# Tail of the layer reordered: last shared-expert group moved out of the final MoE trip and interleaved with the output mix, new banks and buffers for the final adds

A Trainium2 kernel in raw Bass, reviewed for correctness before it was run.

## The reference

~~~python
import numpy as np
import jax
import jax.numpy as jnp
def _softmax(x, axis=-1):
    return jax.nn.softmax(x, axis=axis)
def _gelu(x):
    return jax.nn.gelu(x, approximate=True)
def _silu(x):
    return jax.nn.silu(x)
def _sigmoid(x):
    return jax.nn.sigmoid(x)
def _layernorm(x, axis=-1, eps=1e-05):
    m = jnp.mean(x, axis=axis, keepdims=True)
    v = jnp.var(x, axis=axis, keepdims=True)
    return (x - m) / jnp.sqrt(v + eps)
def _scatter_add(tgt, idx, src, axis=0):
    return tgt.at[idx].add(src)
def _segment_sum(src, seg, n):
    return jax.ops.segment_sum(src, seg, n)
kernel_name = 'mk_prb_d1_jaxref_r8_0ba156'
def setup_inputs(seed: int=0):
    np.random.seed(seed)
    _w = jnp.asarray
    def _L0_attn_setup():
        import jax, jax.numpy as jnp
        import numpy as np
        B, S, D = (4, 512, 256)
        IDENTITY_WEIGHT = 0.5
        ROT_DIM = D // 2
        def _layernorm(x, gamma, beta, eps=1e-05):
            mu = jnp.mean(x, axis=-1, keepdims=True)
            var = jnp.var(x, axis=-1, keepdims=True)
            return (x - mu) * jax.lax.rsqrt(var + eps) * gamma + beta
        def _rotary(t, rot_dim, theta=10000.0):
            seq = t.shape[-2]
            inv_freq = 1.0 / theta ** (jnp.arange(0, rot_dim, 2, dtype=jnp.float32) / rot_dim)
            freqs = jnp.arange(seq, dtype=jnp.float32)[:, None] * inv_freq[None, :]
            freqs = jnp.repeat(freqs, 2, axis=-1)
            cos, sin = (jnp.cos(freqs), jnp.sin(freqs))
            t_rot, t_pass = (t[..., :rot_dim], t[..., rot_dim:])
            x1, x2 = (t_rot[..., 0::2], t_rot[..., 1::2])
            rot_half = jnp.stack([-x2, x1], axis=-1).reshape(t_rot.shape)
            return jnp.concatenate([t_rot * cos + rot_half * sin, t_pass], axis=-1)
        def _cos_sim(x):
            return x / jnp.linalg.norm(x, axis=-1, keepdims=True)
        key = jax.random.key(seed)
        ks = jax.random.split(key, 3)
        scale = 0.02
        return {'X': jax.random.normal(ks[0], (B, S, D), jnp.float32), 'W_in': jax.random.normal(ks[1], (D, 3 * D), jnp.float32) * scale, 'b_in': jnp.zeros((3 * D,), jnp.float32), 'W_out': jax.random.normal(ks[2], (D, D), jnp.float32) * scale, 'b_out': jnp.zeros((D,), jnp.float32), 'gamma': jnp.ones((D,), jnp.float32), 'beta': jnp.zeros((D,), jnp.float32)}
    _L0_attn_in = _L0_attn_setup()
    def _L0_ffn_setup():
        import jax, jax.numpy as jnp
        import numpy as np
        B, S, H = (1, 256, 256)
        E, K, I = (16, 4, 176)
        IS = 352
        CAP = 128
        key = jax.random.key(seed)
        ks = jax.random.split(key, 8)
        sc = 0.02
        return {'hidden_states': jax.random.normal(ks[0], (B, S, H), jnp.float32), 'gate_w': jax.random.normal(ks[1], (E, H), jnp.float32) * sc, 'w_gate': jax.random.normal(ks[2], (E, H, I), jnp.float32) * sc, 'w_up': jax.random.normal(ks[3], (E, H, I), jnp.float32) * sc, 'w_down': jax.random.normal(ks[4], (E, I, H), jnp.float32) * sc, 'sw_gate': jax.random.normal(ks[5], (H, IS), jnp.float32) * sc, 'sw_up': jax.random.normal(ks[6], (H, IS), jnp.float32) * sc, 'sw_down': jax.random.normal(ks[7], (IS, H), jnp.float32) * sc}
    _L0_ffn_in = _L0_ffn_setup()
    _d = {'L0_attn_X': _L0_attn_in['X'], 'L0_attn_W_in': _L0_attn_in['W_in'], 'L0_attn_b_in': _L0_attn_in['b_in'], 'L0_attn_W_out': _L0_attn_in['W_out'], 'L0_attn_b_out': _L0_attn_in['b_out'], 'L0_attn_gamma': _L0_attn_in['gamma'], 'L0_attn_beta': _L0_attn_in['beta'], 'L0_ffn_gate_w': _L0_ffn_in['gate_w'], 'L0_ffn_w_gate': _L0_ffn_in['w_gate'], 'L0_ffn_w_up': _L0_ffn_in['w_up'], 'L0_ffn_w_down': _L0_ffn_in['w_down'], 'L0_ffn_sw_gate': _L0_ffn_in['sw_gate'], 'L0_ffn_sw_up': _L0_ffn_in['sw_up'], 'L0_ffn_sw_down': _L0_ffn_in['sw_down']}
    _x0 = _d['L0_attn_X']
    _d['L0_attn_X'] = jax.random.normal(jax.random.fold_in(jax.random.key(seed), 1), (2, 1024, 256), dtype=_x0.dtype)
    del _x0
    return _d
def reference(L0_attn_X, L0_attn_W_in, L0_attn_b_in, L0_attn_W_out, L0_attn_b_out, L0_attn_gamma, L0_attn_beta, L0_ffn_gate_w, L0_ffn_w_gate, L0_ffn_w_up, L0_ffn_w_down, L0_ffn_sw_gate, L0_ffn_sw_up, L0_ffn_sw_down):
    def _L0_attn_ref(X, W_in, b_in, W_out, b_out, gamma, beta):
        import jax, jax.numpy as jnp
        import numpy as np
        B, S, D = (4, 512, 256)
        IDENTITY_WEIGHT = 0.5
        ROT_DIM = D // 2
        def _layernorm(x, gamma, beta, eps=1e-05):
            mu = jnp.mean(x, axis=-1, keepdims=True)
            var = jnp.var(x, axis=-1, keepdims=True)
            return (x - mu) * jax.lax.rsqrt(var + eps) * gamma + beta
        def _rotary(t, rot_dim, theta=10000.0):
            seq = t.shape[-2]
            inv_freq = 1.0 / theta ** (jnp.arange(0, rot_dim, 2, dtype=jnp.float32) / rot_dim)
            freqs = jnp.arange(seq, dtype=jnp.float32)[:, None] * inv_freq[None, :]
            freqs = jnp.repeat(freqs, 2, axis=-1)
            cos, sin = (jnp.cos(freqs), jnp.sin(freqs))
            t_rot, t_pass = (t[..., :rot_dim], t[..., rot_dim:])
            x1, x2 = (t_rot[..., 0::2], t_rot[..., 1::2])
            rot_half = jnp.stack([-x2, x1], axis=-1).reshape(t_rot.shape)
            return jnp.concatenate([t_rot * cos + rot_half * sin, t_pass], axis=-1)
        def _cos_sim(x):
            return x / jnp.linalg.norm(x, axis=-1, keepdims=True)
        Xn = _layernorm(X, gamma, beta)
        QKV = Xn @ W_in + b_in
        Q, K, V = jnp.split(QKV, 3, axis=-1)
        K = _rotary(K, ROT_DIM)
        V = _rotary(V, ROT_DIM)
        A = jnp.sum(_cos_sim(K) * _cos_sim(V), axis=-2)
        A = (1.0 - IDENTITY_WEIGHT) * A + IDENTITY_WEIGHT
        Y = A[:, None, :] * Q
        Y = Y @ W_out + b_out
        return Y + X
    def _L0_ffn_ref(hidden_states, gate_w, w_gate, w_up, w_down, sw_gate, sw_up, sw_down):
        import jax, jax.numpy as jnp
        import numpy as np
        B, S, H = (1, 256, 256)
        E, K, I = (16, 4, 176)
        IS = 352
        CAP = 128
        b, s, h = hidden_states.shape
        x = hidden_states.reshape(-1, h)
        T = x.shape[0]
        scores = jax.nn.softmax(x @ gate_w.T, axis=-1)
        topk_w, topk_i = jax.lax.top_k(scores, K)
        topk_w = topk_w / (topk_w.sum(-1, keepdims=True) + 1e-20)
        flat_i = topk_i.reshape(-1)
        flat_w = topk_w.reshape(-1)
        order = jnp.argsort(flat_i)
        se = flat_i[order]
        counts = jax.ops.segment_sum(jnp.ones_like(flat_i), flat_i, num_segments=E)
        starts = jnp.cumsum(counts) - counts
        rank = jnp.arange(T * K) - starts[se]
        tok = order // K
        slot = jnp.where(rank < CAP, rank, CAP)
        buf = jnp.full((E, CAP + 1), T, dtype=jnp.int32).at[se, slot].set(tok)[:, :CAP]
        wbuf = jnp.zeros((E, CAP + 1), x.dtype).at[se, slot].set(flat_w[order])[:, :CAP]
        xpad = jnp.concatenate([x, jnp.zeros((1, h), x.dtype)], axis=0)
        xg = xpad[buf]
        gact = jax.nn.silu(jnp.einsum('ech,ehi->eci', xg, w_gate))
        mid = gact * jnp.einsum('ech,ehi->eci', xg, w_up)
        eout = jnp.einsum('eci,eih->ech', mid, w_down) * wbuf[..., None]
        y = jnp.zeros((T + 1, h), x.dtype).at[buf.reshape(-1)].add(eout.reshape(-1, h))[:T]
        shared = jax.nn.silu(x @ sw_gate) * (x @ sw_up) @ sw_down
        return (y + shared).reshape(b, s, h)
    x = L0_attn_X
    xn = _layernorm(x, axis=-1)
    x = x + _L0_attn_ref(xn, L0_attn_W_in, L0_attn_b_in, L0_attn_W_out, L0_attn_b_out, L0_attn_gamma, L0_attn_beta) + _L0_ffn_ref(xn, L0_ffn_gate_w, L0_ffn_w_gate, L0_ffn_w_up, L0_ffn_w_down, L0_ffn_sw_gate, L0_ffn_sw_up, L0_ffn_sw_down)
    return x
_drawn_inputs = setup_inputs
def setup_inputs(seed=0):
    import zlib
    import numpy as np
    out = dict(_drawn_inputs(seed))
    spreads = {'L0_attn_b_in': (0.0, 0.623),
     'L0_attn_b_out': (0.0, 0.518),
     'L0_attn_gamma': (1.0, 0.6),
     'L0_attn_beta': (0.0, 2.0)}
    factors = {'L0_ffn_gate_w': 8.0,
     'L0_ffn_w_gate': 8.0,
     'L0_ffn_w_up': 8.0,
     'L0_ffn_w_down': 8.0,
     'L0_ffn_sw_gate': 5.763,
     'L0_ffn_sw_up': 5.702,
     'L0_ffn_sw_down': 5.69}
    for name, (base, spread) in spreads.items():
        noise = np.random.default_rng([zlib.crc32(name.encode()), seed]).standard_normal(out[name].shape)
        drawn = base * np.exp(spread * noise) if base else spread * noise
        out[name] = jnp.asarray(drawn.astype(out[name].dtype))
    for name, factor in factors.items():
        out[name] = (out[name] * factor).astype(out[name].dtype)
    return out
~~~

## The kernel before

This version passed the check below.

Parts that the change does not touch are left out, as marked.

~~~python
from contextlib import ExitStack
import concourse.bass as bass
from concourse import mybir
P = 128
TOKENS, D, BATCH = 2048, 256, 2
TILES = TOKENS // P
G = 4
GROUPS = TILES // G
GROUPS_B = GROUPS // BATCH
TILES_B = TILES // BATCH
DC = D // P
ROT = D // 2
HALF = ROT // 2
E, TOP, CAP = 16, 4, 128
I = 176
I2 = I - P
UP2 = 64
GU = 2 * P + UP2 + I2
IS = 352
SC = [P, P, IS - 2 * P]
ROW = D + E
SLOT_A, SLOT_B = 8, 16
EPS = 1e-5
GAP_PAIR = (0, 4, 0)
UNIT_BANK = (4, 5, 6, 7, 0, 1, 2, 3)
F32 = mybir.dt.float32
F32R = mybir.dt.float32r
F16 = mybir.dt.float16
I32 = mybir.dt.int32
U32 = mybir.dt.uint32
ALU = mybir.AluOpType
ACT = mybir.ActivationFunctionType
AX = mybir.AxisListType
C_ID = 0
C_TRI = C_ID + P
C_EXP = C_TRI + P
C_ASEL = C_EXP + E
C_I16 = C_ASEL + SLOT_A
C_TOK = C_I16 + E
C_SPARE = C_TOK + TILES
C_ROW = C_SPARE + 1
C_ALL = C_ROW + 2
def layer(nc, x, w_in, bias, wq_t, w_out, gb, w_gu, w_dn, sw_g, sw_u, sw_d,
          trig, consts, out):
    ctx = ExitStack()
    with ctx:
        def sb(name, shape, dt=F32):
            return ctx.enter_context(nc.sbuf_tensor(name, shape, dt))
        def sem(name):
            return ctx.enter_context(nc.semaphore(name))
        def sems(name, n):
            return [sem(f"{name}{i}") for i in range(n)]
        rows = nc.dram_tensor("rows", (TOKENS + CAP, ROW), F32, kind="Internal").ap()
        ysum = nc.dram_tensor("ysum", (TOKENS + CAP, D), F32, kind="Internal").ap()
# ... lines 55 to 129 left out
        idx_g, idx_s = sb("idx_g", [P, G], I32), sb("idx_s", [P, G], I32)
        xg = sb("xg", [P, G, ROW])
        sw_flat = wgu[:, :, :, :].rearrange("p j c n -> p (j c n)")
        swg = sw_flat[:, 0:DC * IS].rearrange("p (c n) -> p c n", c=DC)
        swu = sw_flat[:, DC * IS:2 * DC * IS].rearrange("p (c n) -> p c n", c=DC)
        swd = sw_flat[:, 2 * DC * IS:2 * DC * IS + 3 * D].rearrange("p (c n) -> p c n", c=3)
        ph_flat = ph[:, :, :].rearrange("p j n -> p (j n)")
        xgt = ph_flat[:, 0:2 * DC * P].rearrange("p (k c n) -> p k c n", k=2, c=DC)
        sil = ph_flat[:, 2 * DC * P:4 * DC * P].rearrange("p (k c n) -> p k c n", k=2, c=2)
        mid = junk2[:, :, :].rearrange("p k (c n) -> p k c n", c=2)
        eo = kv[:, :, :].rearrange("p k (j n) -> p (k j) n", n=D)
        sg, smid = sb("sg", [P, 2, G * P]), sb("smid", [P, 2, G * P])
        yin = [b[:, :, :].rearrange("p k (j n) -> p (k j) n", n=D) for b in (sg, smid)]
        smid_s = sb("smid_s", [P, 3, 2, G * P], F32R)
        bank = [ctx.enter_context(nc.psum_tensor(f"bank{i}", [P, 512], F32)) for i in range(8)]
        def f(ap):
            return ap.bitcast(F32)
        x_in = sems("x_in", GROUPS)
        ib_in = sems("ib_in", 2)
        pool_passed, dve_passed, sp_passed = sem("pool_passed"), sem("dve_passed"), sem("sp_passed")
        cst_in, wi_in, trg_in, mix_in, sw_in = (sem(n) for n in ("cst_in", "wi_in", "trg_in", "mix_in", "sw_in"))
        ew_in = sems("ew_in", G)
        ones_set, prep_chain, prep_done, act_prep = sem("ones_set"), sem("prep_chain"), sem("prep_done"), sem("act_prep")
        pool_prep, a_pool, pe_prep = sem("pool_prep"), sem("a_pool"), sem("pe_prep")
        v2_chain, v2_ready, s2_ready, i3_chain = sem("v2_chain"), sem("v2_ready"), sem("s2_ready"), sem("i3_chain")
# ... lines 155 to 164 left out
        m_done, m_hi, m_lo, c_done, c3_done, mix_pe = (sem(n) for n in ("m_done", "m_hi", "m_lo", "c_done", "c3_done", "mix_pe"))
        r_chain, lm_done, exp_done, wd_done, wd_saved = (sem(n) for n in ("r_chain", "lm_done", "exp_done", "wd_done", "wd_saved"))
        mask_done, rank_done, onehot_done, oa_done, table_done, spread_done, slot_done, idx_done = (
            sem(n) for n in ("mask_done", "rank_done", "onehot_done", "oa_done", "table_done", "spread_done", "slot_done", "idx_done"))
        zero_set, pads_saved = sem("zero_set"), sem("pads_saved")
        rows_ready = sem("rows_ready")
        idx_copied = sem("idx_copied")
        gath, scat_done = sems("gath", G), sem("scat_done")
        xt_e, xgt_done, gu_done, silu_done, mid_done, d_done, eo_done = (
            sem(n) for n in ("xt_e", "xgt_done", "gu_done", "silu_done", "mid_done", "d_done", "eo_done"))
        c3_chain = sem("c3_chain")
        sw_hi, sw_lo, const_done = sem("sw_hi"), sem("sw_lo"), sem("const_done")
        xn_in, y_in, out_sent = sem("xn_in"), sems("y_in", 2), sems("out_sent", 2)
        sh_done, sg_done, sm_done, hi_m, lo_m, dn_done, kept = (
            sem(n) for n in ("sh_done", "sg_done", "sm_done", "hi_m", "lo_m", "dn_done", "kept"))
        att_done, half_done, ot_pool, ot_dve = sem("att_done"), sem("half_done"), sem("ot_pool"), sem("ot_dve")
        x_v = x.rearrange("b (t p) d -> p (b t) d", p=P)
        out_v = out.rearrange("b (t p) d -> p (b t) d", p=P)
        rows_v = rows.rearrange("(t p) d -> p t d", p=P)
        ysum_v = ysum.rearrange("(t p) d -> p t d", p=P)
        block = ctx.enter_context(nc.Block())
        def mm3(dst, lt_hi, lt_lo, r_hi, r_lo, start, stop):
            nc.tensor.matmul(dst, lt_hi, r_hi, start=start, stop=False)
            nc.tensor.matmul(dst, lt_hi, r_lo, start=False, stop=False)
            return nc.tensor.matmul(dst, lt_lo, r_hi, start=False, stop=stop)
        @block.sync
        def _(sp):
# ... lines 192 to 199 left out
            for g in range(1, GROUPS):
                load_x(g)
            sp.dma_start(trg[:, :, :], trig.rearrange("(t p) c -> p t c", p=P)).then_inc(trg_in, 16)
            sp.dma_start(swg[:, :, :], sw_g.rearrange("(c p) n -> p c n", p=P)).then_inc(sw_in, 16)
            sp.dma_start(swu[:, :, :], sw_u.rearrange("(c p) n -> p c n", p=P)).then_inc(sw_in, 16)
            sp.dma_start(swd[:, 0:2, :], sw_d[0:2 * P, :].rearrange("(c p) n -> p c n", p=P)).then_inc(sw_in, 16)
            sp.dma_start(swd[0:SC[2], 2, :], sw_d[2 * P:IS, :]).then_inc(sw_in, 16)
            def save_xn(t, q):
                sp.wait_ge(norm_done, t + 2)
                sp.dma_start(rows_v[:, bass.ds(t, 2), 0:D], xn[:, 2 * q:2 * q + 2, :]).then_inc(xn_saved[q], 16)
            def save_xt(t, q):
                sp.wait_ge(lo_done, t + 2)
                sp.dma_start(f(xt_all[:, bass.ds(t, 2), :, :, :]).rearrange("p a h c n -> p (a h c n)"),
                             f(hl[:, 2 * q:2 * q + 2, :, :, :]).rearrange("p a h c n -> p (a h c n)")).then_inc(xt_saved[q], 16)
            def load_ib(t, q):
                sp.dma_start(f(ib[:, 2 * q:2 * q + 2, :]), f(ib_all[:, bass.ds(t, 2), :])).then_inc(ib_in[q], 16)
            save_xn(0, 0)
            save_xn(2, 1)
# ... lines 218 to 230 left out
            save_xt(TILES - 2, 1)
            sp.dma_start(ysum_v[:, 0:TILES, :], x_all[:, :, :]).then_inc(x_saved, 16)
            sp.dma_start(wqt[:, :, :], wq_t.rearrange("(c p) n -> p c n", p=P)).then_inc(mix_in, 16)
            sp.dma_start(wo[:, :, :], w_out.rearrange("(c p) n -> p c n", p=P)).then_inc(mix_in, 16)
# ... lines 235 to 239 left out
            def load_xn(g):
                sp.dma_start(xn[:, :, :], rows_v[:, bass.ds(g * G, G), 0:D]).then_inc(xn_in, 16)
            load_xn(0)
            sp.wait_ge(tab_done, TILES)
# ... lines 244 to 248 left out
            sp.wait_ge(x_saved, 16)
            sp.wait_ge(pads_saved, 32)
            sp.wait_ge(wd_saved, 16)
            sp.sem_inc(rows_ready, 1)
            with sp.Fori(0, E // G - 1) as h:
                for j in range(G):
                    if j == 3:
                        sp.wait_ge(kept, 2 * h + 2)
                        load_xn(h + 1)
                    sp.wait_ge(gu_done, h * G + j + 1)
                    sp.wait_ge(d_done, h * G + j + 1)
                    load_expert(h * G + G + j, j)
            def load_y(g, k):
                sp.dma_start(yin[k][:, :, :], ysum_v[:, bass.ds(g * G, G), :]).then_inc(y_in[k], 16)
            def send(g, k):
                sp.wait_ge(ot_pool, 2 * g + 2)
                sp.wait_ge(ot_dve, 2 * g + 2)
                sp.dma_start(out_v[:, bass.ds(g * G, G), :], sh[:, bass.ds(g * G, G), :]).then_inc(out_sent[k], 16)
            sp.wait_ge(lo_m, 3 * GROUPS)
            sp.wait_ge(scat_done, 16 * E)
            load_y(0, 0)
            load_y(1, 1)
            send(0, 0)
            load_y(2, 0)
            send(1, 1)
            load_y(3, 1)
            for g in (2, 3):
                sp.wait_ge(out_sent[g % 2], 16)
                send(g, g % 2)
            for k in range(2):
                sp.wait_ge(out_sent[k], 32)
            for q in range(2):
                sp.wait_ge(xt_saved[q], 16 * TILES // 4)
        @block.gpsimd
        def _(pool):
            pool.memset(mhalf[:, :], -0.5).then_inc(pool_prep, 1)
            pool.memset(zero[:, :], 0.0).then_inc(zero_set, 1)
            pool.wait_ge(pool_prep, 1)
            def await_ge(signal, count):
                pool.wait_ge(signal, count)
                if not isinstance(count, int):
                    pool.sem_inc(pool_passed, 1)
            def rstd_of(k, a, b):
                pool.wait_ge(stats_done, b // G)
                nc.gpsimd.tensor_tensor(rstd[:, a:b], lt[:, 0, a:b], mhalf[:, 0:b - a], ALU.pow).then_inc(ln_ready, 1)
            def s2_of(k, a, b):
                pool.wait_ge(v2_ready, k)
                nc.gpsimd.tensor_tensor(s2[:, a:b], lt[:, 3, a:b], mhalf[:, 0:b - a], ALU.pow).then_inc(s2_ready, 1)
            def rotate(g, j, half, first):
                t = g * G + j
# ... lines 299 to 304 left out
                await_ge(sq_done, 2 * t + 2)
                nc.gpsimd.tensor_tensor(wprod[:, j:j + 1], nrm[:, j, 0:1], nrm[:, j, 1:2], ALU.mult).then_inc(w_chain, 1)
                await_ge(rot_done, t + 1)
                nc.gpsimd.tensor_tensor(ph[:, j, D:D + ROT], rot[:, 0, :], rot[:, 1, :], ALU.add).then_inc(tab_done, 1)
                await_ge(w_chain, t + 1)
                if not first:
                    await_ge(acc_done_t, t - G + 1)
                nc.gpsimd.tensor_tensor(wtok[:, j:j + 1], wprod[:, j:j + 1], mhalf[:, 0:1], ALU.pow).then_inc(w_ready, 1)
            rstd_of(1, 0, G)
            s2_of(1, 0, G)
            rstd_of(2, G, 2 * G)
            s2_of(2, G, 2 * G)
            pool.wait_ge(trg_in, 16)
            rotate(0, 0, 0, True)
            rstd_of(3, 2 * G, TILES)
# ... lines 320 to 323 left out
            with pool.Fori(1, GROUPS) as g:
                for j in range(G):
                    rotate(g, j, g & (GROUPS_B - 1), False)
            pool.wait_ge(sw_hi, 4)
            nc.gpsimd.tensor_tensor(swg_s[:, :, 1, :], swg[:, :, :], f(swg_s[:, :, 0, :]), ALU.subtract).then_inc(sw_lo, 1)
            nc.gpsimd.tensor_tensor(swu_s[:, :, 1, :], swu[:, :, :], f(swu_s[:, :, 0, :]), ALU.subtract).then_inc(sw_lo, 1)
            def a_link(ins, n):
                ins.then_inc(a_pool, 1)
                pool.wait_ge(a_pool, n)
            pool.wait_ge(ab_done, BATCH)
            a_link(nc.gpsimd.tensor_tensor(aq[:, :, :], ab[:, :, 0:HALF], ab[:, :, HALF:ROT], ALU.add), 1)
            a_link(nc.gpsimd.tensor_tensor(af[:, :, :], ab[:, :, D:D + HALF], ab[:, :, D + HALF:D + ROT], ALU.add), 2)
            a_link(nc.gpsimd.tensor_scalar(aq[:, :, :], aq[:, :, :], 0.25, 0.5, ALU.mult, ALU.add), 3)
            nc.gpsimd.tensor_scalar(arow[:, :, ROT:D], ab[:, :, ROT:D], 0.5, 0.5, ALU.mult, ALU.add).then_inc(arow_done, 1)
            nc.gpsimd.tensor_tensor(arow[:, :, 0:HALF], aq[:, :, :], af[:, :, :], ALU.add).then_inc(arow_done, 1)
            nc.gpsimd.tensor_tensor(arow[:, :, HALF:ROT], aq[:, :, :], af[:, :, :], ALU.subtract).then_inc(arow_done, 1)
            nc.gpsimd.tensor_tensor(swd_s[:, 0:2, 1, :], swd[:, 0:2, :], f(swd_s[:, 0:2, 0, :]), ALU.subtract).then_inc(sw_lo, 1)
            nc.gpsimd.tensor_tensor(swd_s[0:SC[2], 2, 1, :], swd[0:SC[2], 2, :], f(swd_s[0:SC[2], 2, 0, :]), ALU.subtract).then_inc(sw_lo, 1)
            await_ge(onehot_done, 1)
            nc.gpsimd.tensor_tensor(oat[:, :, :, :].rearrange("p t a e -> p t (a e)"), oa[:, :, :, :].rearrange("p t a e -> p t (a e)"),
                                    tok16[:, :].unsqueeze(2).to_broadcast([P, TILES, E * SLOT_A]),
                                    ALU.mult).then_inc(oa_done, 1)
            def gather(e, j, first):
                nc.gpsimd.tensor_copy(idx_g[:, j:j + 1], idx[:, bass.ds(e, 1)]).then_inc(idx_copied, 1)
                await_ge(idx_copied, e + 1 if first else 2 * e - 3)
                nc.gpsimd.indirect_dma_start(out=xg[:, j, :], out_offset=None, in_=rows,
                                             in_offset=bass.IndirectOffsetOnAxis(ap=idx_g[:, j:j + 1], axis=0)).then_inc(gath[j], 16)
            def scatter(e, j, last):
                if not (isinstance(e, int) and e == 0):
                    await_ge(scat_done, 16 * e)
                nc.gpsimd.tensor_copy(idx_s[:, j:j + 1], idx[:, bass.ds(e, 1)]).then_inc(idx_copied, 1)
                await_ge(idx_copied, (E + 1 + e) if last else (2 * e + G + 2))
                nc.gpsimd.indirect_dma_start(out=ysum, out_offset=bass.IndirectOffsetOnAxis(ap=idx_s[:, j:j + 1], axis=0),
                                             in_=eo[:, j, :], in_offset=None, compute_op=ALU.add).then_inc(scat_done, 16)
            await_ge(idx_done, 1)
            await_ge(rows_ready, 1)
            for j in range(G):
                gather(j, j, True)
            def moe_body(h, last=False):
                for j in range(G):
                    e = h * G + j
                    await_ge(eo_done, e + 1)
                    if not last:
                        gather(e + G, j, False)
                    scatter(e, j, last)
            moe_body(0)
            with pool.Fori(1, E // G - 1) as h:
                moe_body(h)
            moe_body(E // G - 1, last=True)
            for g in range(GROUPS):
                pool.wait_ge(y_in[g % 2], 16 * (g // 2 + 1))
                for j in range(0, G, 2):
                    t = g * G + j
                    pool.wait_ge(half_done, t + 2)
                    nc.gpsimd.tensor_tensor(sh[:, t, :], sh[:, t, :], yin[g % 2][:, j, :], ALU.add).then_inc(ot_pool, 1)
        @block.scalar
        def _(act):
            act.dma_start(cst[:, :], consts).then_inc(cst_in, 16)
            act.dma_start(gb_cols[:, :], gb).then_inc(wi_in, 16)
            act.dma_start(bias_row[:, :], bias).then_inc(wi_in, 16)
            act.wait_ge(wi_in, 48)
            for c in range(DC):
                nc.scalar.activation(wkv_s[:, c, 0, :], wi[:, c, D:3 * D], ACT.Copy, scale=gam[:, c:c + 1]).then_inc(act_prep, 1)
            nc.scalar.activation(gt_s[:, :, 0, :], gt[:, :, :], ACT.Copy).then_inc(act_prep, 1)
            def hi(g, j, first):
                t = g * G + j
                if not first:
# ... lines 391 to 396 left out
            def ones_rows(g):
                act.wait_ge(ibt_done, g + 1)
                nc.scalar.activation(ib_all[:, g * G:(g + 1) * G, :], bank[2 + g % 2][0:3, :].rearrange("p (j n) -> p j n", j=G), ACT.Copy).then_inc(ib_done, 1)
            def values(g, j, first):
                t = g * G + j
# ... lines 402 to 440 left out
            body(GROUPS - 1, last=True)
            def shared(g, c, pair):
                n, k, q = SC[c], c % 2, g * 3 + c
                if not (isinstance(g, int) and q < 2):
                    act.wait_ge(sm_done, q - 1 if c else q)
                act.wait_ge(sh_done, q + 1)
                nc.scalar.activation(sg[0:n, k, :], bank[pair][0:n, :], ACT.Silu).then_inc(sg_done, 1)
                act.wait_ge(sm_done, q + 1)
                if not (isinstance(g, int) and g == 0):
                    act.wait_ge(dn_done, 2 * g)
                nc.scalar.activation(smid_s[0:n, c, 0, :], smid[0:n, k, :], ACT.Copy).then_inc(hi_m, 1)
            act.wait_ge(red_done, 1)
            for b in range(BATCH):
# ... lines 454 to 458 left out
            for b in range(BATCH):
                for c in range(DC):
                    act.wait_ge(m_done, b * DC + c + 1)
                    nc.scalar.activation(m_s[:, b, c, 0, :], bank[2 + b * DC + c][:, 0:D], ACT.Copy, scale=gam[:, c:c + 1]).then_inc(m_hi, 1)
            def evac(e, k):
                if not (isinstance(e, int) and e < 2):
                    act.wait_ge(gu_done, e - 1)
                act.wait_ge(xt_e, e + 1)
                nc.scalar.activation(xgt[:, k, :, :], bank[4 + k][:, 0:D].rearrange("p (c n) -> p c n", c=DC),
                                     ACT.Copy).then_inc(xgt_done, 1)
            def silu(e, k):
                if not (isinstance(e, int) and e < 2):
                    act.wait_ge(mid_done, 2 * (e - 1))
                act.wait_ge(gu_done, e + 1)
                nc.scalar.activation(sil[:, k, 0, :], bank[k][:, 0:P], ACT.Silu).then_inc(silu_done, 1)
                nc.scalar.activation(sil[0:I2, k, 1, :], bank[k][0:I2, 2 * P:3 * P], ACT.Silu).then_inc(silu_done, 1)
            def moe_body(h, first=False, last=False):
                for j in range(G):
                    e = h * G + j
                    if not (last and j == G - 1):
                        evac(e + 1, (j + 1) % 2)
                    silu(e, j % 2)
                    if not first and j < 3:
                        shared(h, j, 6)
            act.wait_ge(c_done, 1)
            nc.scalar.activation(c3f[:, :, :], bank[7][0:3, :].rearrange("p (b n) -> p b n", b=BATCH), ACT.Copy).then_inc(c3_chain, 1)
            act.wait_ge(c3_chain, 1)
            nc.scalar.activation(c3h[:, :, :], c3f[:, :, :], ACT.Copy).then_inc(c3_chain, 1)
            evac(0, 0)
            moe_body(0, first=True)
            with act.Fori(1, E // G - 1) as h:
                moe_body(h)
            moe_body(E // G - 1, last=True)
        @block.vector
        def _(dve):
            def stats(g):
                dve.wait_ge(x_in[g], 16)
                if g > 0:
                    dve.wait_ge(st_chain, g * 8)
                for j in range(G):
                    nc.vector.bn_stats(st6[:, j, :], x_all[:, g * G + j, :]).then_inc(st_chain, 1)
                dve.wait_ge(st_chain, g * 8 + G)
                for j in range(G):
                    nc.vector.bn_aggr(mv[:, g * G + j, :], st6[:, j, :]).then_inc(st_chain, 1)
                dve.wait_ge(st_chain, g * 8 + 8)
                nc.vector.tensor_scalar(lt[:, 0, g * G:(g + 1) * G], mv[:, g * G:(g + 1) * G, 1], EPS, None, ALU.add).then_inc(stats_done, 1)
            def second_var(k, a, b):
                dve.wait_ge(ln_ready, k)
# ... lines 507 to 509 left out
                dve.wait_ge(v2_chain, 2 * k)
                nc.vector.tensor_scalar(lt[:, 3, a:b], lt[:, 2, a:b], EPS, None, ALU.add).then_inc(v2_ready, 1)
            def inverse(k, a, b):
                dve.wait_ge(s2_ready, k)
                nc.vector.tensor_tensor(lt[:, 0, a:b], lt[:, 3, a:b], s2[:, a:b], ALU.mult).then_inc(i3_chain, 1)
                dve.wait_ge(i3_chain, 2 * k - 1)
                nc.vector.tensor_copy(ihi[:, a:b], lt[:, 0, a:b]).then_inc(i3_chain, 1)
                dve.wait_ge(i3_chain, 2 * k)
                nc.vector.tensor_copy(i3[:, a:b, 0:2], f(ihi[:, a:b]).unsqueeze(2).to_broadcast([P, b - a, 2])).then_inc(i3_ready, 1)
                nc.vector.tensor_tensor(i3[:, a:b, 2], lt[:, 0, a:b], f(ihi[:, a:b]), ALU.subtract).then_inc(i3_ready, 1)
            def norm(g, j, first):
# ... lines 521 to 542 left out
            def accumulate(g, j, b, first):
# ... lines 544 to 546 left out
                dve.wait_ge(w_ready, t + 1)
                nc.vector.scalar_tensor_tensor(acc[:, b, :], ph[:, j, :], wtok[:, j:j + 1], acc[:, b, :], ALU.mult, ALU.add).then_inc(acc_done_t, 1)
            def scores_read(g, q, first):
                if not first:
# ... lines 551 to 553 left out
            def largest(g):
                s = sc[:, :, :]
                dve.wait_ge(sc_read, 2 * g + 2)
                nc.vector.tensor_scalar(lg[:, bass.ds(g * G, G), :], s, 0.0, None, ALU.add).then_inc(rt_read, 1)
                for j in range(G):
                    nc.vector.max(mx[:, j, :], s[:, j, :]).then_inc(rt_read, 1)
            def places(g):
                s = sc[:, :, :]
                dve.wait_ge(rt_read, g * 11 + 5)
                nc.vector.tensor_scalar(top1[:, bass.ds(g * G, G)], mx[:, :, 0], 0.0, None, ALU.add).then_inc(rt_read, 1)
                for j in range(G):
                    nc.vector.max_index(ix[:, j, :], mx[:, j, :], s[:, j, :]).then_inc(rt_read, 1)
                dve.wait_ge(rt_read, g * 11 + 10)
                nc.vector.tensor_scalar(ixf[:, bass.ds(g * G, G), :], ix[:, :, 0:TOP], 0.0, None, ALU.add).then_inc(rt_read, 1)
            def body(g, first=False, second=False, last=False):
                batch = (lambda k: k // GROUPS_B) if isinstance(g, int) else (lambda k: bass.ds((k >> 1) & 1, 1))
                for j in range(G):
# ... lines 571 to 655 left out
            def keep(g, pair):
                dve.wait_ge(xn_in, 16 * g + 16)
                for q in range(2):
                    dve.wait_ge(dn_done, 2 * g + q + 1)
                    nc.vector.tensor_tensor(sh[:, bass.ds(g * G + 2 * q, 2), :], xn[:, 2 * q:2 * q + 2, :],
                                            bank[pair + q][:, :].rearrange("p (j n) -> p j n", j=2), ALU.add).then_inc(kept, 1)
            dve.wait_ge(rt_read, 11 * GROUPS)
            dve.wait_ge(const_done, 5)
            link(nc.vector.tensor_tensor(eq[:, :, :, :], ixf[:, :, :].unsqueeze(2).to_broadcast([P, TILES, E, TOP]),
                                         iota_k[:, :, :].unsqueeze(1).to_broadcast([P, TILES, E, TOP]), ALU.is_equal))
            with nc.allow_low_precision("a sum of four zeros and ones"):
                nc.vector.tensor_reduce(mask16[:, :, :], eq[:, :, :, :], axis=AX.X, op=ALU.add).then_inc(mask_done, 1)
            nc.vector.tensor_tensor(ex[:, :, :], lg[:, :, :], top1[:, :].unsqueeze(2).to_broadcast([P, TILES, E]), ALU.subtract).then_inc(lm_done, 1)
            dve.wait_ge(mask_done, 1)
            dve.wait_ge(rank_done, 1)
# ... lines 671 to 690 left out
            link(nc.vector.reciprocal(einv[:, :], esum[:, :]))
            nc.vector.tensor_tensor(wd[:, :, :], em[:, :, :], einv[:, :].unsqueeze(2).to_broadcast([P, TILES, E]), ALU.mult).then_inc(wd_done, 1)
            dve.wait_ge(table_done, 1)
            link(nc.vector.tensor_tensor(diag[:, :, :], bank[6][:, 0:E * SLOT_B].rearrange("p (b e) -> p b e", e=E),
                                         cst[:, C_EXP:C_EXP + E].unsqueeze(1).to_broadcast([P, SLOT_B, E]), ALU.mult))
            link(nc.vector.tensor_reduce(tb[:, :], diag[:, :, :], axis=AX.X, op=ALU.add))
            nc.vector.tensor_tensor(spread[:, :, :], tb[:, :].unsqueeze(1).to_broadcast([P, SLOT_A, SLOT_B]),
                                    cst[:, C_ASEL:C_ASEL + SLOT_A].unsqueeze(2).to_broadcast([P, SLOT_A, SLOT_B]), ALU.mult).then_inc(spread_done, 1)
            shared_lo(0, 0)
            dve.wait_ge(slot_done, 1)
            link(nc.vector.tensor_copy(slot_v[:, :], bank[6][:, 256:256 + E]))
            link(nc.vector.tensor_scalar(slot_e[:, :], slot_v[:, :], 0.0, cst[:, C_SPARE:C_SPARE + 1], ALU.is_equal, ALU.mult))
            link(nc.vector.tensor_tensor(slot_f[:, :], slot_v[:, :], slot_e[:, :], ALU.add))
            nc.vector.tensor_scalar(idx[:, :], slot_f[:, :], -1.0, None, ALU.add).then_inc(idx_done, 1)
            dve.wait_ge(acol_done, 1)
            link(nc.vector.tensor_copy(acol[:, :], bank[2][:, 384:384 + BATCH * DC]))
# ... lines 707 to 720 left out
            def gated(e, k):
                if not (isinstance(e, int) and e < 2):
                    dve.wait_ge(d_done, e - 1)
                dve.wait_ge(silu_done, 2 * e + 2)
                nc.vector.tensor_tensor(mid[:, k, 0, :], sil[:, k, 0, :], bank[k][:, P:2 * P], ALU.mult).then_inc(mid_done, 1)
                nc.vector.tensor_tensor(mid[0:I2, k, 1, :], sil[0:I2, k, 1, :], bank[k][UP2:UP2 + I2, 2 * P:3 * P], ALU.mult).then_inc(mid_done, 1)
            def weigh(eh, j, first):
                e = eh * G + j
                if not first:
                    dve.wait_ge(scat_done, 16 * (e - G + 1))
                dve.wait_ge(d_done, e + 1)
                nc.vector.tensor_scalar(eo[:, j, :], bank[2 + j % 2][:, 0:D], xg[:, j, bass.ds(D + e, 1)], None, ALU.mult).then_inc(eo_done, 1)
            def moe_body(h, first=False, second=False):
                for j in range(G):
                    e = h * G + j
                    early = first or (second and j == 0)
                    gated(e, j % 2)
                    if not (first and j == 0):
                        weigh(h + (j - 1) // G, (j - 1) % G, early)
                    if not first:
                        if j < 3:
                            shared_mid(h, j, 6)
                            shared_lo(h, j)
                        else:
                            keep(h, 6)
            moe_body(0, first=True)
            dve.wait_ge(c3_chain, 2)
            link(nc.vector.tensor_tensor(c3l[:, :, :], c3f[:, :, :], f(c3h[:, :, :]), ALU.subtract))
            link(nc.vector.tensor_scalar(c3l[:, :, :], c3l[:, :, :], cst[0:3, C_ROW + 1:C_ROW + 2], None, ALU.mult))
            nc.vector.scalar_tensor_tensor(c3[:, :, :], f(c3h[:, :, :]), cst[0:3, C_ROW:C_ROW + 1], c3l[:, :, :],
                                           ALU.mult, ALU.add).then_inc(c3_done, 1)
            moe_body(1, second=True)
            with dve.Fori(2, E // G) as h:
                moe_body(h)
            weigh(E // G - 1, G - 1, False)
            with dve.Fori(0, BATCH) as b:
                for u in range(TILES_B):
                    t = b * TILES_B + u
                    dve.wait_ge(att_done, t + 1)
                    nc.vector.scalar_tensor_tensor(sh[:, bass.ds(t, 1), :], bank[UNIT_BANK[u]][:, 0:D].unsqueeze(1), s2[:, bass.ds(t, 1)],
                                                   sh[:, bass.ds(t, 1), :], ALU.mult, ALU.add).then_inc(half_done, 1)
            for g in range(GROUPS):
                dve.wait_ge(y_in[g % 2], 16 * (g // 2 + 1))
                for j in range(1, G, 2):
                    t = g * G + j
                    dve.wait_ge(half_done, t + 1)
                    nc.vector.tensor_tensor(sh[:, t, :], sh[:, t, :], yin[g % 2][:, j, :], ALU.add).then_inc(ot_dve, 1)
        @block.tensor
        def _(pe):
            ident = cst[:, C_ID:C_ID + P]
            pe.wait_ge(cst_in, 16)
            def turn(g, j, first):
                t = g * G + j
                pe.wait_ge(norm_done, t + 1)
                if not (first and j < 2):
                    pe.wait_ge(lo_done, t - 1)
                for c in range(DC):
                    last = nc.tensor.transpose(bank[4 + j % 2][:, c * P:(c + 1) * P], xn[:, j, c * P:(c + 1) * P], ident)
                last.then_inc(t_done, 1)
# ... lines 780 to 797 left out
            def keys(g, j, first):
# ... lines 799 to 808 left out
                if first and j == 0:
                    pe.wait_ge(prep_done, 4)
                nc.tensor.matmul(bank[j % 2][:, :], ib[:, j, :], b3[:, :], start=False, stop=True).then_inc(kv_done, 1)
            def body(g, first=False, last=False):
                for j in range(G):
# ... lines 814 to 828 left out
            for c in range(DC):
                nc.tensor.matmul(bank[3][0:3, :], bet3[:, c, :], wi[:, c, D:3 * D], start=c == 0, stop=False)
            nc.tensor.matmul(bank[3][0:3, :], ones3[:, 0:3], bin_row[:, D:3 * D], start=False, stop=True).then_inc(pe_prep, 1)
            turn_rows(0)
            body(0, first=True)
            with pe.Fori(1, GROUPS - 1) as g:
                body(g)
            body(GROUPS - 1, last=True)
            pe.wait_ge(ib_done, GROUPS)
            for c in range(DC):
                for k in range(DC):
# ... lines 840 to 898 left out
            shared(0, 2, GAP_PAIR[2])
            pe.wait_ge(aw_done, 1 + BATCH * DC)
            pe.wait_ge(mix_in, 32)
            for b in range(BATCH):
# ... lines 903 to 924 left out
            def gate_up(e, j, h):
# ... lines 926 to 930 left out
                for q, (lo_, n) in enumerate(((0, P), (P, P), (2 * P, UP2 + I2))):
                    for c in range(DC):
                        last = nc.tensor.matmul(bank[k][0:n, q * P:(q + 1) * P], wgu[:, j, c, lo_:lo_ + n], xgt[:, k, c, :],
                                                start=c == 0, stop=c == DC - 1)
                last.then_inc(gu_done, 1)
            def down(e, j, first):
                k = j % 2
                pe.wait_ge(mid_done, 2 * e + 2)
                if not first:
                    pe.wait_ge(eo_done, e - 1)
                nc.tensor.matmul(bank[2 + k][:, 0:D], mid[:, k, 0, :], wdn[:, j, 0, :], start=True, stop=False)
                nc.tensor.matmul(bank[2 + k][:, 0:D], mid[0:I2, k, 1, :], wdn[0:I2, j, 1, :], start=False, stop=True).then_inc(d_done, 1)
            def moe_body(h, first=False, last=False):
                for j in range(G):
                    e = h * G + j
                    if not (last and j == G - 1):
                        turn_rows_e(e + 1, (j + 1) % G, h + (j + 1) // G)
                    gate_up(e, j, h)
                    if not (first and j == 0):
                        down(e - 1, (j - 1) % G, first and j <= 2)
                    if not first:
                        if j < 3:
                            shared(h, j, 6)
                        else:
                            shared_down(h, 6)
            pe.wait_ge(m_lo, BATCH * DC)
            turn_rows_e(0, 0, 0)
            pe.wait_ge(kept, 2)
            moe_body(0, first=True)
            pe.wait_ge(c3_chain, 1)
            pe.wait_ge(idx_done, 1)
            with pe.Fori(1, E // G - 1) as h:
                moe_body(h)
            moe_body(E // G - 1, last=True)
            down(E - 1, G - 1, False)
            pe.wait_ge(c3_done, 1)
            pe.wait_ge(kept, 2 * GROUPS)
            pe.wait_ge(mid_done, 2 * E)
            for t in range(TILES):
                b, u = t // TILES_B, t % TILES_B
                dst = bank[UNIT_BANK[u]][:, 0:D]
                if b == 0 and UNIT_BANK[u] == 2:
                    pe.wait_ge(eo_done, E)
                if b > 0:
                    pe.wait_ge(half_done, t - TILES_B + 1)
                for d in range(DC):
                    mm3(dst, xt_all[:, t, 0, d, :], xt_all[:, t, 1, d, :], m_s[:, b, d, 0, :], m_s[:, b, d, 1, :], d == 0, False)
                nc.tensor.matmul(dst, ib_all[:, t, :], c3[:, b, :], start=False, stop=True).then_inc(att_done, 1)
def kernel(L0_attn_X, L0_attn_W_in, L0_attn_b_in, L0_attn_W_out, L0_attn_b_out, L0_attn_gamma, L0_attn_beta,
           L0_ffn_gate_w, L0_ffn_w_gate, L0_ffn_w_up, L0_ffn_w_down, L0_ffn_sw_gate, L0_ffn_sw_up, L0_ffn_sw_down):
    import numpy as np
    import concourse.bacc as bacc
    from concourse.bass_utils import run_bass_kernel_spmd as run
    order = np.concatenate([np.arange(0, ROT, 2), np.arange(1, ROT, 2), np.arange(ROT, D)])
    w_in, b_in = np.asarray(L0_attn_W_in), np.asarray(L0_attn_b_in)
    cols = np.concatenate([order + k * D for k in range(3)])
    w_gate, w_up = np.asarray(L0_ffn_w_gate), np.asarray(L0_ffn_w_up)
    gap = np.zeros((E, D, UP2 - I2), np.float32)
    w_gu = np.concatenate([w_gate[:, :, :P], w_up[:, :, :P], w_gate[:, :, P:], gap, w_up[:, :, P:]], axis=2)
    seq = TOKENS // BATCH
# ... lines 991 to 1015 left out
    for name, a in ins.items():
        a = np.ascontiguousarray(a)
        arrays[f"in_{name}"] = a
        args.append(nc.dram_tensor(f"in_{name}", a.shape, mybir.dt.from_np(a.dtype), kind="ExternalInput").ap())
    args.append(nc.dram_tensor("out", (BATCH, TOKENS // BATCH, D), F32, kind="ExternalOutput").ap())
# ... lines 1021 to 1024 left out
~~~

## The change

The last MoE trip no longer carries the shared-expert work of group 3. That work runs after the trip, interleaved on the tensor, scalar and vector engines with the attention-output matmuls of groups 0 to 2, so the PE stays fed while the scatters finish. The four `ysum` groups get buffers of their own in the dead expert-weight storage and can all be loaded at once. Each output group is sent as soon as its adds are done, and the last group goes out in two halves.

~~~diff
--- before.py
+++ after.py
@@ -21,9 +21,9 @@
 ROW = D + E
 SLOT_A, SLOT_B = 8, 16
 EPS = 1e-5
 GAP_PAIR = (0, 4, 0)
-UNIT_BANK = (4, 5, 6, 7, 0, 1, 2, 3)
+OUT_BANK = (4, 5, 0, 1)
 F32 = mybir.dt.float32
 F32R = mybir.dt.float32r
 F16 = mybir.dt.float16
 I32 = mybir.dt.int32
@@ -138,9 +138,10 @@
         sil = ph_flat[:, 2 * DC * P:4 * DC * P].rearrange("p (k c n) -> p k c n", k=2, c=2)
         mid = junk2[:, :, :].rearrange("p k (c n) -> p k c n", c=2)
         eo = kv[:, :, :].rearrange("p k (j n) -> p (k j) n", n=D)
         sg, smid = sb("sg", [P, 2, G * P]), sb("smid", [P, 2, G * P])
-        yin = [b[:, :, :].rearrange("p k (j n) -> p (k j) n", n=D) for b in (sg, smid)]
+        w_flat, d_flat = sw_flat, trg[:, :, :].rearrange("p t n -> p (t n)")
+        yin = [r[:, k * G * D:(k + 1) * G * D].rearrange("p (j n) -> p j n", n=D) for r in (w_flat, d_flat) for k in range(2)]
         smid_s = sb("smid_s", [P, 3, 2, G * P], F32R)
         bank = [ctx.enter_context(nc.psum_tensor(f"bank{i}", [P, 512], F32)) for i in range(8)]
         def f(ap):
             return ap.bitcast(F32)
@@ -173,9 +174,9 @@
         xt_e, xgt_done, gu_done, silu_done, mid_done, d_done, eo_done = (
             sem(n) for n in ("xt_e", "xgt_done", "gu_done", "silu_done", "mid_done", "d_done", "eo_done"))
         c3_chain = sem("c3_chain")
         sw_hi, sw_lo, const_done = sem("sw_hi"), sem("sw_lo"), sem("const_done")
-        xn_in, y_in, out_sent = sem("xn_in"), sems("y_in", 2), sems("out_sent", 2)
+        xn_in, y_in, out_sent = sem("xn_in"), sems("y_in", GROUPS), sems("out_sent", GROUPS + 1)
         sh_done, sg_done, sm_done, hi_m, lo_m, dn_done, kept = (
             sem(n) for n in ("sh_done", "sg_done", "sm_done", "hi_m", "lo_m", "dn_done", "kept"))
         att_done, half_done, ot_pool, ot_dve = sem("att_done"), sem("half_done"), sem("ot_pool"), sem("ot_dve")
         x_v = x.rearrange("b (t p) d -> p (b t) d", p=P)
@@ -257,27 +258,23 @@
                         load_xn(h + 1)
                     sp.wait_ge(gu_done, h * G + j + 1)
                     sp.wait_ge(d_done, h * G + j + 1)
                     load_expert(h * G + G + j, j)
-            def load_y(g, k):
-                sp.dma_start(yin[k][:, :, :], ysum_v[:, bass.ds(g * G, G), :]).then_inc(y_in[k], 16)
-            def send(g, k):
+            sp.wait_ge(gu_done, E)
+            sp.wait_ge(d_done, E)
+            sp.wait_ge(scat_done, 16 * E)
+            for g in range(GROUPS):
+                sp.dma_start(yin[g][:, :, :], ysum_v[:, g * G:(g + 1) * G, :]).then_inc(y_in[g], 16)
+            for g in range(GROUPS - 1):
                 sp.wait_ge(ot_pool, 2 * g + 2)
                 sp.wait_ge(ot_dve, 2 * g + 2)
-                sp.dma_start(out_v[:, bass.ds(g * G, G), :], sh[:, bass.ds(g * G, G), :]).then_inc(out_sent[k], 16)
-            sp.wait_ge(lo_m, 3 * GROUPS)
-            sp.wait_ge(scat_done, 16 * E)
-            load_y(0, 0)
-            load_y(1, 1)
-            send(0, 0)
-            load_y(2, 0)
-            send(1, 1)
-            load_y(3, 1)
-            for g in (2, 3):
-                sp.wait_ge(out_sent[g % 2], 16)
-                send(g, g % 2)
-            for k in range(2):
-                sp.wait_ge(out_sent[k], 32)
+                sp.dma_start(out_v[:, g * G:(g + 1) * G, :], sh[:, g * G:(g + 1) * G, :]).then_inc(out_sent[g], 16)
+            for q in range(2):
+                t = TILES - G + 2 * q
+                sp.wait_ge(ot_dve, 2 * GROUPS - 2 + 2 * q + 2)
+                sp.dma_start(out_v[:, t:t + 2, :], sh[:, t:t + 2, :]).then_inc(out_sent[GROUPS - 1 + q], 16)
+            for sent in out_sent:
+                sp.wait_ge(sent, 16)
             for q in range(2):
                 sp.wait_ge(xt_saved[q], 16 * TILES // 4)
         @block.gpsimd
         def _(pool):
@@ -369,14 +366,14 @@
             moe_body(0)
             with pool.Fori(1, E // G - 1) as h:
                 moe_body(h)
             moe_body(E // G - 1, last=True)
-            for g in range(GROUPS):
-                pool.wait_ge(y_in[g % 2], 16 * (g // 2 + 1))
+            for g in range(GROUPS - 1):
+                pool.wait_ge(y_in[g], 16)
                 for j in range(0, G, 2):
                     t = g * G + j
-                    pool.wait_ge(half_done, t + 2)
-                    nc.gpsimd.tensor_tensor(sh[:, t, :], sh[:, t, :], yin[g % 2][:, j, :], ALU.add).then_inc(ot_pool, 1)
+                    pool.wait_ge(half_done, t + 1)
+                    nc.gpsimd.tensor_tensor(sh[:, t, :], sh[:, t, :], yin[g][:, j, :], ALU.add).then_inc(ot_pool, 1)
         @block.scalar
         def _(act):
             act.dma_start(cst[:, :], consts).then_inc(cst_in, 16)
             act.dma_start(gb_cols[:, :], gb).then_inc(wi_in, 16)
@@ -477,9 +474,9 @@
                     e = h * G + j
                     if not (last and j == G - 1):
                         evac(e + 1, (j + 1) % 2)
                     silu(e, j % 2)
-                    if not first and j < 3:
+                    if not first and not last and j < 3:
                         shared(h, j, 6)
             act.wait_ge(c_done, 1)
             nc.scalar.activation(c3f[:, :, :], bank[7][0:3, :].rearrange("p (b n) -> p b n", b=BATCH), ACT.Copy).then_inc(c3_chain, 1)
             act.wait_ge(c3_chain, 1)
@@ -488,8 +485,10 @@
             moe_body(0, first=True)
             with act.Fori(1, E // G - 1) as h:
                 moe_body(h)
             moe_body(E // G - 1, last=True)
+            for c in range(3):
+                shared(GROUPS - 1, c, 6)
         @block.vector
         def _(dve):
             def stats(g):
                 dve.wait_ge(x_in[g], 16)
@@ -729,16 +728,16 @@
                 if not first:
                     dve.wait_ge(scat_done, 16 * (e - G + 1))
                 dve.wait_ge(d_done, e + 1)
                 nc.vector.tensor_scalar(eo[:, j, :], bank[2 + j % 2][:, 0:D], xg[:, j, bass.ds(D + e, 1)], None, ALU.mult).then_inc(eo_done, 1)
-            def moe_body(h, first=False, second=False):
+            def moe_body(h, first=False, second=False, last=False):
                 for j in range(G):
                     e = h * G + j
                     early = first or (second and j == 0)
                     gated(e, j % 2)
                     if not (first and j == 0):
                         weigh(h + (j - 1) // G, (j - 1) % G, early)
-                    if not first:
+                    if not first and not last:
                         if j < 3:
                             shared_mid(h, j, 6)
                             shared_lo(h, j)
                         else:
@@ -749,23 +748,32 @@
             link(nc.vector.tensor_scalar(c3l[:, :, :], c3l[:, :, :], cst[0:3, C_ROW + 1:C_ROW + 2], None, ALU.mult))
             nc.vector.scalar_tensor_tensor(c3[:, :, :], f(c3h[:, :, :]), cst[0:3, C_ROW:C_ROW + 1], c3l[:, :, :],
                                            ALU.mult, ALU.add).then_inc(c3_done, 1)
             moe_body(1, second=True)
-            with dve.Fori(2, E // G) as h:
+            with dve.Fori(2, E // G - 1) as h:
                 moe_body(h)
+            moe_body(E // G - 1, last=True)
             weigh(E // G - 1, G - 1, False)
-            with dve.Fori(0, BATCH) as b:
-                for u in range(TILES_B):
-                    t = b * TILES_B + u
+            def mix(g):
+                for j in range(G):
+                    t = g * G + j
                     dve.wait_ge(att_done, t + 1)
-                    nc.vector.scalar_tensor_tensor(sh[:, bass.ds(t, 1), :], bank[UNIT_BANK[u]][:, 0:D].unsqueeze(1), s2[:, bass.ds(t, 1)],
-                                                   sh[:, bass.ds(t, 1), :], ALU.mult, ALU.add).then_inc(half_done, 1)
-            for g in range(GROUPS):
-                dve.wait_ge(y_in[g % 2], 16 * (g // 2 + 1))
-                for j in range(1, G, 2):
+                    nc.vector.scalar_tensor_tensor(sh[:, t, :], bank[OUT_BANK[j]][:, 0:D], s2[:, t:t + 1], sh[:, t, :], ALU.mult, ALU.add).then_inc(half_done, 1)
+            def add_y(g, tiles):
+                dve.wait_ge(y_in[g], 16)
+                for j in tiles:
                     t = g * G + j
                     dve.wait_ge(half_done, t + 1)
-                    nc.vector.tensor_tensor(sh[:, t, :], sh[:, t, :], yin[g % 2][:, j, :], ALU.add).then_inc(ot_dve, 1)
+                    nc.vector.tensor_tensor(sh[:, t, :], sh[:, t, :], yin[g][:, j, :], ALU.add).then_inc(ot_dve, 1)
+            for c in range(3):
+                shared_mid(GROUPS - 1, c, 6)
+                shared_lo(GROUPS - 1, c)
+                mix(c)
+            for g in range(GROUPS - 1):
+                add_y(g, (1, 3))
+            keep(GROUPS - 1, 6)
+            mix(GROUPS - 1)
+            add_y(GROUPS - 1, range(G))
         @block.tensor
         def _(pe):
             ident = cst[:, C_ID:C_ID + P]
             pe.wait_ge(cst_in, 16)
@@ -947,9 +955,9 @@
                         turn_rows_e(e + 1, (j + 1) % G, h + (j + 1) // G)
                     gate_up(e, j, h)
                     if not (first and j == 0):
                         down(e - 1, (j - 1) % G, first and j <= 2)
-                    if not first:
+                    if not first and not last:
                         if j < 3:
                             shared(h, j, 6)
                         else:
                             shared_down(h, 6)
@@ -963,20 +971,22 @@
                 moe_body(h)
             moe_body(E // G - 1, last=True)
             down(E - 1, G - 1, False)
             pe.wait_ge(c3_done, 1)
-            pe.wait_ge(kept, 2 * GROUPS)
             pe.wait_ge(mid_done, 2 * E)
-            for t in range(TILES):
-                b, u = t // TILES_B, t % TILES_B
-                dst = bank[UNIT_BANK[u]][:, 0:D]
-                if b == 0 and UNIT_BANK[u] == 2:
-                    pe.wait_ge(eo_done, E)
-                if b > 0:
-                    pe.wait_ge(half_done, t - TILES_B + 1)
-                for d in range(DC):
-                    mm3(dst, xt_all[:, t, 0, d, :], xt_all[:, t, 1, d, :], m_s[:, b, d, 0, :], m_s[:, b, d, 1, :], d == 0, False)
-                nc.tensor.matmul(dst, ib_all[:, t, :], c3[:, b, :], start=False, stop=True).then_inc(att_done, 1)
+            def mixed(g):
+                for j in range(G):
+                    t, b, dst = g * G + j, g // GROUPS_B, bank[OUT_BANK[j]][:, 0:D]
+                    if g > 0:
+                        pe.wait_ge(half_done, t - G + 1)
+                    for d in range(DC):
+                        mm3(dst, xt_all[:, t, 0, d, :], xt_all[:, t, 1, d, :], m_s[:, b, d, 0, :], m_s[:, b, d, 1, :], d == 0, False)
+                    nc.tensor.matmul(dst, ib_all[:, t, :], c3[:, b, :], start=False, stop=True).then_inc(att_done, 1)
+            for c in range(3):
+                shared(GROUPS - 1, c, 6)
+                mixed(c)
+            shared_down(GROUPS - 1, 6)
+            mixed(GROUPS - 1)
 def kernel(L0_attn_X, L0_attn_W_in, L0_attn_b_in, L0_attn_W_out, L0_attn_b_out, L0_attn_gamma, L0_attn_beta,
            L0_ffn_gate_w, L0_ffn_w_gate, L0_ffn_w_up, L0_ffn_w_down, L0_ffn_sw_gate, L0_ffn_sw_up, L0_ffn_sw_down):
     import numpy as np
     import concourse.bacc as bacc
~~~

## The check

The check is the build for the chip, then a run in the instruction-level simulator with its race detector on. The run must end, and the outputs must be finite and agree with the reference within bounds. The ways it can end:

A. it passes
B. a data race: two accesses to the same memory (SBUF, PSUM or DRAM) that nothing orders, a PSUM bank conflict among them
C. a semaphore race: a wait that different increments can meet, or an increment or clear that is not ordered with a wait and can change what the wait sees
D. deadlock or hang: instructions wait on each other for ever, whether the build finds the cycle, the simulator stops, or the run times out
E. NaN or inf turns up in an output or on the way
F. wrong values: finite, but they differ from the reference by more than the check allows
G. a read of memory that was never written or still holds another tile's data, or an access out of bounds
H. the build refuses the kernel: no space, an operand or instruction that the hardware rules do not allow, or a check of the builder such as low-precision accumulation
I. the chip stops the program with an error

## The review, before the run

**Same-engine order on `sh` for group 3 (least trust).** `keep(GROUPS - 1, 6)` writes `sh` tiles 12–13 and then 14–15 on the vector engine, taking `kept` to 7 and 8. `mix(GROUPS - 1)` follows at once on the same engine, and each op reads and rewrites `sh[:, t, :]` for t = 12..15.

The only wait in `mix` is `dve.wait_ge(att_done, t + 1)`. The old code was safe through the PE: `pe.wait_ge(kept, 2 * GROUPS)` stood before every output matmul, so any `att_done` implied that all eight `keep` writes had completed. That line is deleted.

- `mixed(3)` on the PE waits only for `half_done >= t - G + 1`, that is 9 to 12. Those increments come from `mix(2)`, which precedes `keep(3)`.
- `shared_down(3)` produces the `dn_done` that `keep(3)` consumes, so it cannot wait for `kept` 7 or 8.
- `att_done` 13..16 can therefore arrive with `kept` still at 6, and nothing on the vector engine waits for `kept`.
- `add_y(0..2)` stands before `keep`, so its waits do not help.

Program order does not close this. The Trainium skill's page "VectorE: DVE Perf Modes" says the drain between vector ops does not make a same-engine read-after-write safe without a semaphore. The kernel follows that rule elsewhere: `link(...)`, the `st_chain` waits, and `dve.wait_ge(half_done, t + 1)` in `add_y` on the engine's own result. On timing the values would probably come out right, but a race detector that requires a completion wait has an unordered write and read of `sh`.

**Groups 0–2 of `sh`.** `keep(2)` reads banks 6 and 7, which `shared(3, 0, 6)` overwrites. The PE must therefore already hold `kept >= 6` there (the body is not shown). `mixed(0..2)` follow it, so `att_done` carries that order. Safe.

**PSUM banks.** `OUT_BANK` is 4, 5, 0, 1, disjoint from the shared pair 6/7 and the `down` banks 2/3.
- Banks 0/1 are free after `pe.wait_ge(mid_done, 2 * E)`, since `gated` also waited for `silu_done`.
- Banks 4/5 should be free because `gate_up` consumes `xgt` after `evac` (its wait is not shown).
- Reuse after four tiles is covered by `half_done >= t - G + 1`.

**`yin` buffers.**
- `wgu` holds 4·2·368 = 2944 floats per partition against the 2048 needed.
- `trg` has eight tiles. It needs 256 columns to hold 2048 floats, which fits cosine and sine at width 128 each.
- SP waits for `gu_done` E, `d_done` E and `scat_done` 16·E before loading, which covers the last expert-weight reads and every scatter into `ysum`.
- Each load has its own `y_in[g]`.

**Output counts.** `ot_pool` ends at 6. `ot_dve` is 6 after three groups and 10 at the end. Sends wait for 2, 4, 6, then 8 and 10, which match tiles 12–13 and 14–15. The five `out_sent` semaphores each reach 16.

**Pool adds.** `half_done >= t + 1` is enough, because `mix` increments in tile order on one engine.

**Deadlock.** The PE runs shared(c), mixed(c) three times, then `shared_down`, then mixed(3). The vector engine runs mid, lo, mix in the same order, then adds, `keep`, `mix`. ACT runs `shared` after its last `silu`. SP's `kept` waits in its loop stop at 6, which `keep(2)` supplies. No cycle found.

**Trip counts.** The vector loop is now h = 2 only, with h = 3 unrolled. `weigh(3 + (0 - 1) // 4, 3)` is expert 11, as before. The integer forms of `shared_mid` and `shared_lo` are already exercised by `moe_body(1)`.

**Numerics.** The sums have the same terms. Five more semaphores should fit.

Chances: A 0.11, B 0.80, C 0.02, D 0.02, E 0.01, F 0.01, G 0.01, H 0.02, I 0.00.

Forecast: B

## The result

The version failed with a data race.

~~~text
RaceCondition: Single-core race (core 0)
READ(x_all) without proper synchronization with prior op WRITE(x_all) which is DVE instruction #339, but this READ is only synchronized with DVE instructions through #332.
Prior Instruction I-1890 : DVE TensorTensor wait:S[dn_done]>=7 out=[dt.float32@x_all_set+3072:[[4096, 128], [1, 512]]] in=[dt.float32@xn_set:[[1024, 128], [1, 512]], dt.float32@bank6_set:[[512, 128], [1, 512]]] op=AluOpType.add  update:S[kept]++1
Current Instruction I-1894 : DVE TensorScalarPtr wait:S[att_done]>=13 out=[dt.float32@x_all_set+3072:[[4096, 128], [1, 256]]] in=[dt.float32@bank4_set:[[512, 128], [1, 256]], dt.float32@s2_set+12:[[16, 128], [1, 1]], dt.float32@x_all_set+3072:[[4096, 128], [1, 256]]] op0=AluOpType.mult reverse0=False op1=AluOpType.add reverse1=False apply_transpose=False is_tensor_scalar_addr=False is_scalar_tensor_tensor=True is_tensor_tensor_scan=False negate_second_output=False  update:S[half_done]++1
~~~

## The repair

A later version passed the same check. Against the failing version:

~~~diff
--- before.py
+++ after.py
@@ -748,18 +748,19 @@
             link(nc.vector.tensor_scalar(c3l[:, :, :], c3l[:, :, :], cst[0:3, C_ROW + 1:C_ROW + 2], None, ALU.mult))
             nc.vector.scalar_tensor_tensor(c3[:, :, :], f(c3h[:, :, :]), cst[0:3, C_ROW:C_ROW + 1], c3l[:, :, :],
                                            ALU.mult, ALU.add).then_inc(c3_done, 1)
             moe_body(1, second=True)
             with dve.Fori(2, E // G - 1) as h:
                 moe_body(h)
             moe_body(E // G - 1, last=True)
             weigh(E // G - 1, G - 1, False)
             def mix(g):
+                dve.wait_ge(kept, 2 * g + 2)
                 for j in range(G):
                     t = g * G + j
                     dve.wait_ge(att_done, t + 1)
                     nc.vector.scalar_tensor_tensor(sh[:, t, :], bank[OUT_BANK[j]][:, 0:D], s2[:, t:t + 1], sh[:, t, :], ALU.mult, ALU.add).then_inc(half_done, 1)
             def add_y(g, tiles):
                 dve.wait_ge(y_in[g], 16)
                 for j in tiles:
                     t = g * G + j
                     dve.wait_ge(half_done, t + 1)
~~~

## Why

**The two instructions.** The message names the buffer `x_all`, and the write starts at offset 3072. A tile is 256 columns, so 3072 is tile 12. The definition of `sh` is not printed, but the offset shows that `sh` lies on `x_all`.

- Prior, I-1890: it waits for `S[dn_done]>=7`, reads `bank6`, writes 512 columns and increments `kept`. In `keep(g, pair)` the wait is `2 * g + q + 1`, which is 7 for g = 3, q = 0. It writes tiles 12 and 13.
- Current, I-1894: it waits for `S[att_done]>=13`, reads `bank4` and `s2_set+12`, and reads and rewrites tile 12. This is `mix(GROUPS - 1)` at j = 0, t = 12, where `OUT_BANK[0]` is 4.

**Why nothing orders them.** Both run on the vector engine, and `keep(GROUPS - 1, 6)` stands directly before `mix(GROUPS - 1)`. The only wait in `mix` is `dve.wait_ge(att_done, t + 1)`. For t = 12 that signal comes from `mixed(3)` on the PE, which waited for `half_done >= t - G + 1 = 9`. The value 9 is reached by the j = 0 op of `mix(2)`, which precedes `keep(3)`.

`shared_down(GROUPS - 1, 6)` precedes `mixed(3)`, but it produces the `dn_done` that `keep(3)` waits for. It cannot carry `keep(3)`'s completion back.

Before the change, the PE ran `pe.wait_ge(kept, 2 * GROUPS)` ahead of every output matmul. Any `att_done` therefore implied all eight increments of `kept`. The change moved the last `keep` after three groups of output matmuls. The wait could not stay at its old place, because its eighth increment now depends on later PE work. It was removed, and no later wait took its role for group 3.

**The numbers in the message.** The write is DVE instruction #339. The three calls `add_y(g, (1, 3))` put six adds before it, which gives #333 to #338. The last op of `mix(2)`, tile 11, is then #332. The last `add_y` op waits for `half_done >= 12`, which is that op's completion. This matches "only synchronized with DVE instructions through #332". The numbering is a count from the code; the tool does not label the instructions.

**The repair.** It adds one line at the head of `mix`: `dve.wait_ge(kept, 2 * g + 2)`. For g = 3 it waits for 8. The eighth increment comes from the q = 1 op of `keep(3)`, so both halves, tiles 12–13 and 14–15, have completed before `mix(3)` reads them.

It cures the fault: the wait is for the completion of the writes in question. It cannot hang, since at each call the needed increments come from earlier ops of the same engine: 2, 4, 6 and 8.

For g = 0, 1 and 2 the line was not needed by the checker. The failing run issued those three calls earlier in the vector stream and the report names only the g = 3 pair. There `keep(g)` was already ordered: `pe.wait_ge(kept, 2)` covers group 0. For group 1, `keep(2)` waits for `xn_in` 48, and SP issued that load after `kept` 4. The order for group 2 passes through bodies not printed.

**What is not settled.** The failing run stopped at the race, so whether its values would have matched is unknown. The unordered pairs of tiles 13, 14 and 15 follow from the same code but were not reported separately. A wait only before `mix(GROUPS - 1)` should suffice (not run).

## On a chip

Harm is possible in principle but not expected from what is shown. The page "VectorE: DVE Perf Modes" reports stale same-engine reads between consecutive vector ops without a semaphore, but also that one intervening vector op removed them, and here the q = 1 op of `keep` lies between the write of tiles 12–13 and the read of tile 12, with two `mix` ops before the read of tile 14. No chip run of this kernel is shown.

## The review in hindsight

The review named the fault and the right letter. The deciding step was to ask what `att_done` still implied once `pe.wait_ge(kept, 2 * GROUPS)` was gone: "`att_done` 13..16 can therefore arrive with `kept` still at 6, and nothing on the vector engine waits for `kept`." It tested each substitute: `half_done` 9 to 12 comes from `mix(2)`, `shared_down(3)` feeds `keep(3)`, and `add_y` stands before it. The message agrees: it names the `keep` and `mix` ops of group 3, and synchronization that stops before `keep`.

One omission bears on the chip rather than the verdict. The review cites the page's rule that the drain makes no same-engine read-after-write safe, but leaves out that one intervening vector op removed the effect in the measurements. The second `keep` op is such an op.

## What to carry to other kernels

When a wait is deleted or work is moved past it, list every pair of accesses the wait ordered, including pairs on one engine that were ordered only by a detour through another engine's signal. For each pair, find the signal that now carries the first op's completion, and check with counts that it can be raised only after that op has completed. Two vector ops in program order alone do not count as ordered for a read after a write; check that the second waits on the first one's increment or on a signal that can be raised only after it, or that an explicit drain stands between them.
